# A change to a kernel

A Trainium2 kernel in Tile for eight cores. Each change is traced through the code before it is run; then its result is given, and at the end why.

## The reference

~~~python
import numpy as np
import jax
import jax.numpy as jnp
def _softmax(x, axis=-1):
    return jax.nn.softmax(x, axis=axis)
def _gelu(x):
    return jax.nn.gelu(x, approximate=True)
def _silu(x):
    return jax.nn.silu(x)
def _sigmoid(x):
    return jax.nn.sigmoid(x)
def _layernorm(x, axis=-1, eps=1e-05):
    m = jnp.mean(x, axis=axis, keepdims=True)
    v = jnp.var(x, axis=axis, keepdims=True)
    return (x - m) / jnp.sqrt(v + eps)
def _scatter_add(tgt, idx, src, axis=0):
    return tgt.at[idx].add(src)
def _segment_sum(src, seg, n):
    return jax.ops.segment_sum(src, seg, n)
kernel_name = 'mk_rec_standalone_d1_rec_r8_a2f685'
def setup_float32(seed: int=0):
    np.random.seed(seed)
    _w = jnp.asarray
    def _rec_inputs():
        import jax
        import jax.numpy as jnp
        _rk = jax.random.key(0)
        r_entity_idxs = jax.random.bernoulli(jax.random.fold_in(_rk, 1), 0.5, (1024, 12500)).astype(jnp.float32)
        return r_entity_idxs
    r_entity_idxs = _rec_inputs()
    def _L0_rec_setup():
        import jax, jax.numpy as jnp
        import numpy as np
        BATCH = 256
        N_ENTITIES = 12500
        LATENT = 128
        key = jax.random.key(0)
        k1, k2 = jax.random.split(key)
        entity_idxs = jax.random.randint(k1, (BATCH, N_ENTITIES), 0, 2).astype(jnp.float32)
        W = jax.random.normal(k2, (LATENT, N_ENTITIES), dtype=jnp.float32) * (1.0 / np.sqrt(N_ENTITIES))
        return {'entity_idxs': entity_idxs, 'W': W}
    _L0_rec_all = _L0_rec_setup()
    _L0_rec_in = {k: v for k, v in _L0_rec_all.items() if k in ('W',)}
    del _L0_rec_all
    return {'r_entity_idxs': r_entity_idxs, 'L0_rec_W': _L0_rec_in['W']}
def reference_float32(r_entity_idxs, L0_rec_W):
    import jax
    import jax.numpy as jnp
    def _L0_rec_ref(entity_idxs, W):
        import jax, jax.numpy as jnp
        import numpy as np
        BATCH = 256
        N_ENTITIES = 12500
        LATENT = 128
        entities = jnp.einsum('be,le->bl', entity_idxs, W)
        s = jnp.sum(entity_idxs, axis=1)
        s_safe = jnp.where(s != 0, s, 1.0)
        scale = jnp.where(s != 0, 1.0 / s_safe, 1.0)
        return entities * scale[:, None]
    y = _L0_rec_ref(r_entity_idxs, L0_rec_W)
    return y
_drawn_inputs = setup_float32
def setup_float32(seed=0):
    import zlib
    import numpy as np
    out = dict(_drawn_inputs(seed))
    spreads = {}
    factors = {}
    for name, (base, spread) in spreads.items():
        noise = np.random.default_rng([zlib.crc32(name.encode()), seed]).standard_normal(out[name].shape)
        drawn = base * np.exp(spread * noise) if base else spread * noise
        out[name] = jnp.asarray(drawn.astype(out[name].dtype))
    for name, factor in factors.items():
        out[name] = (out[name] * factor).astype(out[name].dtype)
    return out
def setup_inputs():
    return {k: jnp.asarray(v).astype(jnp.bfloat16) for k, v in setup_float32(0).items()}
def reference(**inputs):
    out = reference_float32(**{k: v.astype(jnp.float32) for k, v in inputs.items()})
    return jax.tree.map(lambda v: v.astype(jnp.bfloat16), out)
~~~

## The kernel

This version passes the check below.

~~~python
import concourse.bass as bass
from concourse import mybir
from concourse.libnrt import ArmIdentity
from concourse.masks import make_identity
from concourse.replica_groups import get_dma_mask_from_physical
BF = mybir.dt.bfloat16
F32 = mybir.dt.float32
U32 = mybir.dt.uint32
ALU = mybir.AluOpType
P = 128
E = 12500
CE = 1536
G = CE // 4
NB = 8
CB = G // 64
REM0 = 8 * CE
REM = E - REM0
LOADS = [(0, 4), (4, 8), (12, 4), (16, 4), (20, 4), (24, 4), (28, 4)]
POOL = {3: (2, 3)}
SETS = ((1, 0, 2, 5), (3, 4), (6, 7))
FIRST = (0, 4, 6)
REDUCER = {0: 1, 1: 2, 2: 7, 3: 4, 4: 5}
BLOCK = {r: k for k, r in REDUCER.items()}
LEFT = {0: (2, 5), 1: (1, 0), 2: (3, 4), 3: (6, 7)}
LEFT_OF = {k: r for r, ks in LEFT.items() for k in ks}
OWN = [k for k in range(NB) if k not in REDUCER]
HL = 64
GROUPS = [list(range(8))]
PE_, ACT_, POOL_, SP_, DVE_ = (
    mybir.EngineType.PE,
    mybir.EngineType.Activation,
    mybir.EngineType.Pool,
    mybir.EngineType.SP,
    mybir.EngineType.DVE,
)
def input_shard_spec():
    return {}
def kernel(tc, ins, outs):
    nc = tc.nc
    x, w, out = ins["r_entity_idxs"], ins["L0_rec_W"], outs[0]
    phys_of = {a.logical: a.pa for a in (ArmIdentity(k, n=128) for k in range(128))}
    def mask(src, dst):
        return get_dma_mask_from_physical(phys_of[src].phys, phys_of[dst].phys)
    def units(dst, ranks):
        return sum(mask(dst - dst % 8 + q, dst).bit_count() for q in ranks)
    with (
        tc.tile_pool(name="sb", bufs=1) as sb,
        tc.tile_pool(name="ps", bufs=1, space=bass.MemoryType.PSUM) as ps,
        tc.manual_schedule(engines={PE_, ACT_, DVE_, POOL_, SP_}),
    ):
        ident = sb.tile([P, P], BF, name="ident")
        wst = sb.tile([P, 4, G], BF, name="wst")
        wtr = sb.tile([P, CB, P], U32, name="wtr")
        wt1 = sb.tile([P, CB, 2, 129], BF, name="wt1")
        xst = [
            sb.tile([P, n, G], BF, name=f"xst{h0}") for h0, n in LOADS
        ]
        def staged(k):
            for t, (h0, n) in zip(xst, LOADS):
                if h0 <= 4 * k < h0 + n:
                    return t[:].rearrange("p (h u) e -> p u h e", h=4)[:, k - h0 // 4]
        xtr = [sb.tile([P, CB, P], U32, name=f"xtr{k}") for k in range(NB)]
        xl = sb.tile([P, 2, 256], BF, name="xl")
        wl = sb.tile([P, 256], BF, name="wl")
        xlt = sb.tile([P, 2, 2 * P], BF, name="xlt")
        wlt = sb.tile([P, 2, 129], BF, name="wlt")
        part = [sb.tile([P, 130], BF, name=f"part{k}") for k in range(NB)]
        recv1 = sb.tile([P, 9, 130], BF, name="recv1")
        recv2 = sb.tile([P, len(OWN) - 1, 9, 130], BF, name="recv2")
        r7 = sb.tile([P, 2, 9, HL], BF, name="r7")
        gotl = sb.tile([P, 2, 130], BF, name="gotl")
        s7 = sb.tile([P, 9], F32, name="s7")
        y = [sb.tile([P, len(b), P], BF, name=f"yq{q}") for q, b in enumerate(SETS)]
        y1 = sb.tile([P, P], BF, name="y1")
        pairs = sb.tile([P, 3, P], BF, name="pairs")
        gate = sb.tile([P, 2], U32, name="gate")
        small = sb.tile([P, 4, 2, 4], F32, name="small")
        part = [p[:] for p in part]
        for j, k in enumerate(OWN[:-1]):
            part[k] = recv2[:, j, 7, :]
        nc.vector.memset(wt1[:, :, :, 128:129], 1.0)
        nc.vector.memset(wlt[:, :, 128:129], 1.0)
        IH = ("i h", "h i", "h i")
        def place(k):
            return next((q, b.index(k)) for q, b in enumerate(SETS) if k in b)
        def rows(k, cols):
            q, t = place(k)
            n = len(SETS[q])
            v = x[FIRST[q] * P : (FIRST[q] + n) * P, cols]
            return v.rearrange(f"({IH[q]} t) e -> t i h e", h=4, t=n)[t]
        def load_piece(eng, r, k, j, h):
            eng.dma_start(
                out=xst[j][:, 4 * k + h - LOADS[j][0], :],
                in_=rows(k, slice(r * CE, (r + 1) * CE))[:, h, :].rearrange(
                    "i (g e) -> g i e", g=4
                ),
            )
        def load(eng, r, dst, src, groups=range(4)):
            for g in groups:
                c = r * CE + g * G
                eng.dma_start(
                    out=dst[32 * g : 32 * g + 32, :, :],
                    in_=src(slice(c, c + G)),
                )
        def load_block(eng, r, j, groups=range(4)):
            load(eng, r, xst[j][:], lambda c: rows(LOADS[j][0] // 4, c), groups)
        def load_left(eng, r):
            cols = slice(E - 256, E)
            if r in LEFT:
                q, t = place(LEFT[r][0])
                n = len(SETS[q])
                v = x[FIRST[q] * P : (FIRST[q] + n) * P, cols].rearrange("(p t) e -> p t e", t=n)
                eng.dma_start(out=xl[:], in_=v[:, t : t + 2, :])
            else:
                eng.dma_start(out=xl[0:1, 0, :], in_=x[0:1, cols])
        def pair(cols):
            return x[: 4 * P, cols].rearrange("(i s u) e -> u i s e", s=8, u=2)[0]
        for arm in tc.SwitchCoreId([SP_, POOL_], n=128):
            r = arm.logical % 8
            for h in range(LOADS[0][1]):
                load_piece(nc.gpsimd, r, 0, 0, h)
            n = P if r in LEFT else 1
            nc.gpsimd.dma_start(out=wl[0:n, :], in_=w[0:n, E - 256 : E])
            load(nc.sync, r, wst[:], lambda c: w[:, c].rearrange("(h i) e -> i h e", i=32))
            for j in range(1, len(LOADS) - 3):
                h0, n = LOADS[j]
                if n == 8:
                    load(nc.sync, r, xst[j][:], pair)
                else:
                    load_block(nc.sync, r, j, [g for g in range(4) if g not in POOL.get(j, ())])
                if n == 8:
                    load_left(nc.sync, r)
            for k, h in ((5, 0), (5, 1), (5, 2), (6, 1), (6, 3), (7, 0), (7, 2)):
                load_piece(nc.sync, r, k, k - 1, h)
        make_identity(nc, ident[:])
        def turn(dst, src, c0, c1):
            nc.vector.transpose(
                out=dst[:, :, c0:c1, :],
                in_=src[:, :, 64 * c0 : 64 * c1].bitcast(U32),
            )
        for c in range(0, CB, 2):
            turn(wtr[:].rearrange("p c (h i) -> p h c i", h=4), wst[:], c, c + 2)
            nc.scalar.copy(
                out=wt1[:, c : c + 2, :, 0:128].rearrange("p c t l -> p c l t"),
                in_=wtr[:, c : c + 2, :].bitcast(BF).rearrange("p c (l t) -> p c l t", t=2),
            )
        def keep_busy(acc, n):
            for _ in range(n):
                nc.tensor.matmul(
                    acc[:],
                    lhsT=wtr[:, CB - 1, 0:64].bitcast(BF),
                    rhs=wtr[:, CB - 2 : CB, :].bitcast(BF).rearrange("p c e -> p (c e)"),
                    start=True,
                    stop=True,
                )
        def evac(dst, acc):
            nc.scalar.copy(out=dst[:, 0:128], in_=acc[:, 0:128])
            nc.scalar.copy(out=dst.bitcast(F32)[:, 64:65], in_=acc[:, 128:129])
        def turns(k, sizes=(4,), cuts=((0, CB),)):
            t, h, dst = staged(k), 0, xtr[k][:].rearrange(f"p c ({IH[place(k)[0]]}) -> p h c i", h=4)
            for q, n in enumerate(sizes):
                for c0, c1 in cuts if q == len(sizes) - 1 else [(0, CB)]:
                    turn(dst[:, h : h + n], t[:, h : h + n, :], c0, c1)
                h += n
        def product(k, acc, l0=0, l1=129, cols=range(CB)):
            xb = xtr[k][:].bitcast(BF).rearrange("p c (b t) -> p c t b", t=2)
            for c in cols:
                for t in range(2):
                    nc.tensor.matmul(
                        acc[:, 0 : l1 - l0],
                        lhsT=xb[:, c, t, :],
                        rhs=wt1[:, c, t, l0:l1],
                        start=(c == 0 and t == 0),
                        stop=(c == CB - 1 and t == 1),
                    )
        sizes = [128, REM - 128]
        accr = ps.tile([P, 512], F32, name="accr")
        accl = ps.tile([P, 512], F32, name="accl")
        tp = accl[:].bitcast(BF).rearrange("p (q j e) -> p q j e", q=2, j=4)
        def left_turn():
            o = 256 - REM
            wp = accr[:, 384:512].bitcast(BF).rearrange("p (q e) -> p q e", q=2)
            for q, sz in enumerate(sizes):
                c = slice(o + q * P, o + q * P + sz)
                nc.tensor.transpose(wp[0:sz, q, :], wl[:, c], ident[:])
                for t in range(2):
                    nc.tensor.transpose(tp[0:sz, q, t, :], xl[:, t, c], ident[:])
            for q, sz in enumerate(sizes):
                nc.scalar.copy(out=wlt[0:sz, q, 0:128], in_=wp[0:sz, q, :])
                nc.scalar.copy(
                    out=xlt[0:sz, q, :], in_=tp[0:sz, q, 0:2, :].rearrange("p a e -> p (a e)")
                )
        def left(r):
            dsts = [accr[:, 129 * i : 129 * i + 129] for i in range(2)]
            for t, k in enumerate(LEFT[r]):
                for q, sz in enumerate(sizes):
                    nc.tensor.matmul(
                        dsts[t],
                        lhsT=xlt[0:sz, q, t * P : t * P + P],
                        rhs=wlt[0:sz, q, :],
                        start=q == 0,
                        stop=q == 1,
                    )
            for t, k in enumerate(LEFT[r]):
                src = dsts[t]
                if k == 7:
                    nc.scalar.copy(out=s7[:, 8:9], in_=src[:, 128:129])
                    for b in range(2):
                        nc.scalar.copy(out=r7[:, b, 8, :], in_=src[:, HL * b : HL * b + HL])
                elif k == 5:
                    evac(recv2[:, 0, 8, :], src)
                else:
                    evac(gotl[:, t, :], src)
        def fold(acc, srcs, n=P, start=False):
            for j, s in enumerate(srcs):
                nc.tensor.matmul(
                    acc[:, 0:n],
                    lhsT=ident[:],
                    rhs=s,
                    start=start and j == 0,
                    stop=j == len(srcs) - 1,
                    skip_group_check=True,
                )
        def sums(got):
            return got.bitcast(F32)[..., 64]
        def divisor(sm, parts):
            nc.vector.reduce_sum(out=sm[:, :, 0], in_=parts, axis=mybir.AxisListType.X)
            nc.vector.scalar_tensor_tensor(
                out=sm[:, :, 1],
                in0=sm[:, :, 0],
                scalar=0.0,
                in1=sm[:, :, 0],
                op0=ALU.is_equal,
                op1=ALU.add,
            )
            nc.vector.reciprocal(out=sm[:, :, 2], in_=sm[:, :, 1])
        with tc.collective(
            replica_groups=GROUPS, shared_outs=[recv1[:], recv2[:], r7[:], s7[:], y[0][:], y[1][:]], sems=7
        ) as cc:
            s1, s3a, s3b, s6near, s6far, s7a, s7b = cc.sems
            sent = [0] * 128
            def push(me, to, dst, src, sem):
                pa = phys_of[to]
                m = mask(me, to)
                sent[me] += m.bit_count()
                cc.remote_dma(
                    dst,
                    src,
                    remote_sem=sem,
                    local_sem=s6far,
                    dma_engine_mask=m,
                    pid=pa.pnc,
                    routing_id=pa.rid,
                )
            turns_of = [ps.tile([P, 512], F32, name=f"acct{j}") for j in range(2)]
            acc = [
                ps.tile([P, 512], F32, name=f"acc{k}") if k in OWN else turns_of[k % 2]
                for k in range(NB)
            ]
            acc7 = [ps.tile([P, 512], F32, name="acc7b"), acc[NB - 1]]
            def row_block(k):
                if k:
                    turns(k, (2, 2) if k == 5 else (4,))
                else:
                    turns(k, (1, 1, 1, 1), ((0, CB // 2), (CB // 2, CB)))
                product(k, acc[k])
                evac(part[k], acc[k])
            def to_reducer(me, k):
                r = REDUCER[k]
                if me % 8 == r:
                    nc.gpsimd.tensor_copy(recv1[:, r, :], part[k])
                else:
                    push(me, me - me % 8 + r, recv1[:, me % 8, :], part[k], s1)
            def peers(r):
                return [q for q in range(8) if q != r]
            keep_busy(acc[NB - 1], 4)
            row_block(0)
            row_block(1)
            for arm in tc.SwitchCoreId([POOL_], n=128):
                for j, groups in POOL.items():
                    load_block(nc.gpsimd, arm.logical % 8, j, groups)
                for k, h in ((5, 3), (6, 0), (6, 2), (7, 1), (7, 3)):
                    if k == 6 and h == 0:
                        nc.gpsimd.tensor_copy(gate[:], xtr[1][:, 0, 0:2])
                    load_piece(nc.gpsimd, arm.logical % 8, k, k - 1, h)
            for k in (2, 3, 4):
                turns(k)
            turns(5, (2, 2))
            turns(6, (2, 2), ((0, CB // 2), (CB // 2, CB)))
            turn7, t7 = xtr[7][:].rearrange(f"p c ({IH[place(7)[0]]}) -> p h c i", h=4), staged(7)
            for h0, h1, c0, c1 in (
                (0, 2, 0, CB),
                (2, 3, 0, 2),
                (3, 4, 0, 2),
                (2, 4, 2, 4),
                (2, 4, 4, CB),
            ):
                turn(turn7[:, h0:h1], t7[:, h0:h1, :], c0, c1)
            def last_block():
                product(7, acc7[1], HL, 129, range(2))
                product(7, acc7[0], 0, HL, range(2))
                product(7, acc7[1], HL, 129, range(2, CB))
                product(7, acc7[0], 0, HL, range(2, CB))
                nc.scalar.copy(out=s7[:, 7:8], in_=acc7[1][:, HL : HL + 1])
            def y_of(k):
                q, t = place(k)
                return y[q][:, t, :]
            def store(eng, q):
                eng.dma_start(
                    out=out[FIRST[q] * P : (FIRST[q] + len(SETS[q])) * P, :].rearrange(
                        "(p t) l -> p t l", p=P
                    ),
                    in_=y[q][:],
                )
            for arm in tc.SwitchCoreId([PE_, ACT_, DVE_, POOL_, SP_], n=128):
                me, r = arm.logical, arm.logical % 8
                base = me - r
                if r in LEFT:
                    left_turn()
                for k in (2, 3, 4, 5, 6):
                    product(k, acc[k])
                    evac(part[k], acc[k])
                    if k == 3 and r in LEFT:
                        left(r)
                if r:
                    last_block()
                    for b in (1, 0):
                        nc.scalar.copy(out=r7[:, b, 7, :], in_=acc7[b][:, 0:HL])
                if r in LEFT:
                    for t, k in enumerate(LEFT[r]):
                        if k in REDUCER:
                            push(me, base + REDUCER[k], recv1[:, 8, :], gotl[:, t, :], s1)
                        elif k == 6:
                            push(me, base, recv2[:, 1, 8, :], gotl[:, t, :], s6near)
                        elif k == 7:
                            push(me, base, s7[:, 8:9], s7[:, 8:9], s6near)
                            for b in range(2):
                                push(me, base, r7[:, b, 8, :], r7[:, b, 8, :], s6near)
                if not r:
                    nc.gpsimd.tensor_copy(gate[:].bitcast(BF)[:, 0:2], part[4][:, 0:2])
                for k in (4, 3, 0, 1, 2, 5, 6):
                    if k in REDUCER:
                        to_reducer(me, k)
                    elif r:
                        sem = s1 if k < 6 else s6far if r > 3 else s6near
                        push(me, base, recv2[:, OWN.index(k), r - 1, :], part[k], sem)
                if r:
                    push(me, base, s7[:, r - 1 : r], s7[:, 7:8], s7a)
                    for b in (1, 0):
                        push(me, base, r7[:, b, r - 1, :], r7[:, b, 7, :], s7a if b else s7b)
                if r in REDUCER.values():
                    cc.wait_inc(s1, units(me, peers(r) + [LEFT_OF[BLOCK[r]]]), acquire=[recv1[:]])
                    sm = small[:, 0, 0:1, :]
                    divisor(sm, sums(recv1[:].rearrange("p (n r) e -> p n r e", n=1)))
                    lo, hi = slice(0, HL), slice(HL, P)
                    fold(accr, [recv1[:, j, lo] for j in range(9)], HL, start=True)
                    nc.scalar.mul(y1[:, lo], accr[:, lo], sm[:, 0, 2:3])
                    fold(
                        acc[6], [recv1[:, j, hi] for j in range(9)], HL, start=True
                    )
                    nc.vector.tensor_scalar_mul(y1[:, hi], acc[6][:, 0:HL], sm[:, 0, 2:3])
                    for c in (lo, hi):
                        push(me, base, y_of(BLOCK[r])[:, c], y1[:, c], (s3a, s3b)[place(BLOCK[r])[0]])
                if not r:
                    last_block()
                    got = [recv2[:, 0, 0:7, :]]
                    cc.wait_inc(s1, units(me, peers(0)), acquire=got)
                    nc.vector.tensor_tensor(
                        out=pairs[:],
                        in0=recv2[:, 0, 0:3, 0:128],
                        in1=recv2[:, 0, 3:6, 0:128],
                        op=ALU.add,
                    )
                    fold(acc[5], [recv2[:, 0, j, 0:128] for j in (8, 6)])
                    fold(acc[5], [pairs[:, j, :] for j in range(3)])
                    sm = small[:, 0, 0:1, :]
                    divisor(sm, sums(recv2[:, 0:1]))
                    nc.scalar.mul(y_of(5), acc[5][:, 0:128], sm[:, 0, 2:3])
                    got = recv2[:, 1, :, :]
                    cc.wait_inc(
                        s6far,
                        units(me, [4, 5, 6, 7]) + sent[me],
                        acquire=[got[:, 3:7, :]],
                        block_collective=True,
                    )
                    fold(acc[6], [got[:, j, 0:128] for j in range(3, 7)])
                    near = [got[:, 0:3, :], got[:, 8, :], r7[:, :, 8, :], s7[:, 8:9]]
                    cc.wait_inc(s6near, units(me, [1, 2, 3, 3, 3, 3, 3]), acquire=near)
                    for b in (1, 0):
                        fold(acc7[b], [r7[:, b, 8, :]], HL)
                    fold(acc[6], [got[:, j, 0:128] for j in (8, 0, 1, 2)])
                    sm = small[:, 1, 0:1, :]
                    divisor(sm, sums(recv2[:, 1:2]))
                    nc.scalar.mul(y_of(6), acc[6][:, 0:128], sm[:, 0, 2:3])
                    cc.wait_inc(s7a, 2 * units(me, peers(0)), acquire=[r7[:, 1, 0:7, :], s7[:, 0:7]])
                    fold(acc7[1], [r7[:, 1, j, :] for j in range(7)], HL)
                    sm = small[:, 2, 0:1, :]
                    divisor(sm, s7[:].rearrange("p (n r) -> p n r", n=1))
                    nc.vector.tensor_scalar_mul(y_of(7)[:, HL:P], acc7[1][:, 0:HL], sm[:, 0, 2:3])
                    cc.wait_inc(s7b, units(me, peers(0)), acquire=[r7[:, 0, 0:7, :]])
                    fold(acc7[0], [r7[:, 0, j, :] for j in range(7)], HL)
                    nc.scalar.mul(y_of(7)[:, 0:HL], acc7[0][:, 0:HL], sm[:, 0, 2:3])
                    near = [y_of(k) for k in range(3)]
                    cc.wait_inc(s3a, 2 * units(me, [1, 2, 7]), acquire=near)
                    store(nc.sync, 0)
                    cc.wait_inc(s3b, 2 * units(me, [4, 5]), acquire=[y[1][:]])
                    store(nc.gpsimd, 1)
                    store(nc.scalar, 2)
                if r:
                    cc.wait_inc(s6far, sent[me], block_collective=True)
~~~

## The check

Each version is built for the chip and then run in the instruction-level simulator with its race detector on. The run must end, and the outputs must be finite and agree with the reference within bounds. A version can fail by a data race, a semaphore race, a deadlock, NaN or inf, wrong values, a read of memory that it has not written, or a refusal by the build. The simulator fills memory that was never written with NaN and refuses most reads of bytes that still belong to an earlier tile. Tile gives a tile its slot at its first write; tiles of one tag take their slots in the order in which the code first writes them, while other ready work may be reordered; a deadlock over slots is found when the kernel is built.

## Change 1, to the kernel above

~~~diff
--- before.py
+++ after.py
@@ -322,6 +322,10 @@
                     evac(part[k], acc[k])
                     if k == 3 and r in LEFT:
                         left(r)
+                lo, hi = slice(0, HL), slice(HL, P)
+                if r in LEFT and r in BLOCK:
+                    cc.wait_inc(s1, units(me, peers(r) + [LEFT_OF[BLOCK[r]]]), acquire=[recv1[:]])
+                    fold(accr, [recv1[:, j, lo] for j in range(9)], HL, start=True)
                 if r:
                     last_block()
                     for b in (1, 0):
@@ -349,11 +353,12 @@
                     for b in (1, 0):
                         push(me, base, r7[:, b, r - 1, :], r7[:, b, 7, :], s7a if b else s7b)
                 if r in REDUCER.values():
-                    cc.wait_inc(s1, units(me, peers(r) + [LEFT_OF[BLOCK[r]]]), acquire=[recv1[:]])
+                    if r not in LEFT:
+                        cc.wait_inc(s1, units(me, peers(r) + [LEFT_OF[BLOCK[r]]]), acquire=[recv1[:]])
                     sm = small[:, 0, 0:1, :]
                     divisor(sm, sums(recv1[:].rearrange("p (n r) e -> p n r e", n=1)))
-                    lo, hi = slice(0, HL), slice(HL, P)
-                    fold(accr, [recv1[:, j, lo] for j in range(9)], HL, start=True)
+                    if r not in LEFT:
+                        fold(accr, [recv1[:, j, lo] for j in range(9)], HL, start=True)
                     nc.scalar.mul(y1[:, lo], accr[:, lo], sm[:, 0, 2:3])
                     fold(
                         acc[6], [recv1[:, j, hi] for j in range(9)], HL, start=True
~~~

### Trace

1. The hunks in order.
Hunk 1 adds, after the products of blocks 2 to 6 and before `last_block()`, the names `lo, hi`. Under `r in LEFT and r in BLOCK` it also adds a `cc.wait_inc(s1, ...)` acquiring all of `recv1`, and nine matmuls into `accr[:, 0:64]` reading `recv1[:, 0..8, 0:64]`.
Hunk 2 leaves the old wait and the old `lo` fold only for reducers outside `LEFT`. The divisor, the `hi` fold and the pushes of `y1` stay where they were.
No tile, pool tag or shape changes.

2. Which ranks take the new branch? `BLOCK` inverts `REDUCER` to {1:0, 2:1, 7:2, 4:3, 5:4}. `LEFT` has keys 0, 1, 2, 3. The intersection is ranks 1 and 2; ranks 4, 5 and 7 keep the old path. Each reducer still waits once on `s1`, and the expected total is unchanged. `lo` and `hi` are now bound on every arm before use, so no name is missing.

3. Is the early `accr` use legal? `left(r)` ran at k == 3, writing `accr[:, 0:258]`, and its results were copied out by ACT (`evac(gotl[:, t, :], src)`). The fold's first matmul has `start=True`. The Trainium skill's PSUM page says such a matmul clears the bits of the whole bank on the written quadrants, not the data. Nothing later accumulates on the leftovers, and ACT reads of `accr` precede the fold in the code, so tracked dependencies order them. `last_block()` uses `acc7`, other tiles. This closes without a fault.

4. What does rank 1's wait count? `peers(1)` is 0, 2, 3, 4, 5, 6, 7. `BLOCK[1]` is 0 and `LEFT_OF[0]` is 1, since `LEFT[1] = (1, 0)`. So the list is seven peers plus rank 1 itself: the eighth share is an increment that rank 1 makes on its own `s1`.

5. Where is that increment issued? In `if r in LEFT: for t, k in enumerate(LEFT[r])`, with t = 1, k = 0: `push(me, base + REDUCER[k], recv1[:, 8, :], gotl[:, t, :], s1)` targets base + 1. That line now stands after the wait, after `last_block()` and after the `r7` copies. Before the change the wait stood below every such push. `tc.manual_schedule` lists all five engines, so the printed order is what each follows. The wait cannot be met until a later line runs, and its missing share is `units(1, [1])`.

6. Can the later push run while the wait stands? Its source `gotl` is ready from k == 3, so data does not hold it. The engines that `cc.wait_inc` and `cc.remote_dma` occupy are not printed. If they share a queue, the push never issues. The push also names `recv1[:, 8, :]`, which the wait acquires and the fold reads at j = 8; if that destination is tracked as local, it queues behind the fold, which is the same cycle. If neither holds, the push could pass.

7. Rank 2 on the same lines: `BLOCK[2]` is 1, `LEFT_OF[1]` is 1. It waits for peers and for rank 1's leftover of block 1, pushed at t = 0 behind rank 1's wait. Rank 1 needs rank 2's `part[0]`, pushed by `to_reducer(me, 0)` behind rank 2's own wait. With waits that hold the pushes, ranks 1 and 2 block each other as well, even apart from the self-push.

8. Who writes the reducer's own slot? `to_reducer` does `nc.gpsimd.tensor_copy(recv1[:, r, :], part[k])` on k == 0 for rank 1 and k == 1 for rank 2. That line is now after the fold, which reads `recv1[:, 1, 0:64]` (rank 2: `recv1[:, 2, 0:64]`). No earlier line writes that slot and no peer pushes into it. The tracked order is read, then write. If the wait were passed, the fold would read unwritten bytes, NaN in the simulator.

9. Correction to step 6's scope: with the wait on another queue, Pool's copy is held by the fold, but rank 1's pushes of the leftovers and of blocks 4 and 3 precede it, and rank 2 pushes block 0 before its copy of block 1. The copy alone therefore closes no cycle; the stall rests on the wait-before-push order.

10. Remaining places: ranks 4, 5 and 7 are unchanged, and `divisor` and the `hi` fold read `recv1` after the copy. Rank 0 waits for `s3a` from ranks 1 and 2, so it starves with them.

11. Weighing: the version is broken either way. The wait by rank 1 for its own later push is met first and points to a hang. The read of the unwritten slot lies behind that wait and is the fallback. Forecast: deadlock.

Verdict before the run: it deadlocks (chance of passing: 3 in 100).

### Result

The version read memory that it had not written, or went out of bounds.

~~~text
concourse.bass_interp.WorkerFailure: Worker process crashed during simulation: 2 (exit code 1)
Worker 2 raised RuntimeError: Attempt to read data for sbuf tensor recv1_133 (id: 34) accessed memory that's uninitialized
~~~

## Trying a fix

Step 8 found it: worker 2 is rank 1, `recv1_133` is `recv1`, and the early fold reads `recv1[:, 1, 0:64]` before `to_reducer(me, 0)` writes it. A repair must put that copy and the sends ahead of the wait, since `acquire=[recv1[:]]` would also hold a later copy.

~~~diff
--- before.py
+++ after.py
@@ -324,11 +324,4 @@
                         left(r)
                 lo, hi = slice(0, HL), slice(HL, P)
-                if r in LEFT and r in BLOCK:
-                    cc.wait_inc(s1, units(me, peers(r) + [LEFT_OF[BLOCK[r]]]), acquire=[recv1[:]])
-                    fold(accr, [recv1[:, j, lo] for j in range(9)], HL, start=True)
-                if r:
-                    last_block()
-                    for b in (1, 0):
-                        nc.scalar.copy(out=r7[:, b, 7, :], in_=acc7[b][:, 0:HL])
                 if r in LEFT:
                     for t, k in enumerate(LEFT[r]):
@@ -349,5 +342,11 @@
                         sem = s1 if k < 6 else s6far if r > 3 else s6near
                         push(me, base, recv2[:, OWN.index(k), r - 1, :], part[k], sem)
+                if r in LEFT and r in BLOCK:
+                    cc.wait_inc(s1, units(me, peers(r) + [LEFT_OF[BLOCK[r]]]), acquire=[recv1[:]])
+                    fold(accr, [recv1[:, j, lo] for j in range(9)], HL, start=True)
                 if r:
+                    last_block()
+                    for b in (1, 0):
+                        nc.scalar.copy(out=r7[:, b, 7, :], in_=acc7[b][:, 0:HL])
                     push(me, base, s7[:, r - 1 : r], s7[:, 7:8], s7a)
                     for b in (1, 0):
~~~

Ranks 1 and 2 now fill their own slot and issue every `s1` push before the wait is declared, and the fold still precedes `last_block()` on the tensor engine. No count or space changes. The new risk is a cycle through the `s7a` and `s7b` pushes, which now follow the wait; they name neither `recv1` nor `s1`, and no `s1` share depends on block 7, so it weighs little. Chance of passing: 88 in 100.

The patched version passed the check.

The run confirms that the read fault is gone and that no fault hidden behind it shows in the check; the patched version was not run on a chip. The patch cures the fault and gives up nothing of the change: the early fold still precedes `last_block()`. "A repair must put that copy and the sends ahead of the wait" asks too much: the own copy has to precede the fold, and no run shows that the sends must move. Nor is the order of the `s7a` and `s7b` pushes a new risk of the patch: in change 1 they already stood below the wait of ranks 1 and 2.

## Why change 1 failed

The deciding rule is a settled fact: by default `cc.wait_inc` holds no engine; it orders this core's later accesses of the `acquire=` buffers. Its count covers pushed shares, not a reducer's own slot, which a local copy fills. Before the change the `to_reducer` loop stood above the `lo` fold, so the tracked order was write, then read.

A chip (not run) would sum stale SBUF bytes into the first 64 columns of blocks 0 and 1: wrong values.

The trace in hindsight. Step 8 had the fault: "No earlier line writes that slot and no peer pushes into it." Step 11 ranked it behind a hang that does not exist. Step 6 is where the ranking went wrong: it left open whether the wait and the push "share a queue", and step 11 then treated the stall as met first. The default wait occupies no queue. The code hints at this, since `block_collective=True` is written only on the `s6far` waits.

Step 7's mutual block, step 9's "the stall rests on the wait-before-push order" and step 10's starving rank 0 all fall with it. Step 6's second route is not borne out either: for k = 0 `base + REDUCER[k]` is rank 1 itself, but nothing printed shows that the push is held by the local fold. The patched version places these pushes above the wait, so its pass does not test that route. Step 4's count is right.

In the failing version the slot's read precedes its only writer in the tracked order, whatever the wait does. That certainty should have outranked a stall resting on unprinted behaviour.

To carry over. When a change hoists a read of a gather buffer, list the writer of every slot, the core's own local copy included, and see that a local writer still stands above the read, since the semaphore count covers only pushed shares. A default `cc.wait_inc` holds no engine and orders later accesses of its `acquire=` buffers, so its place alone does not hold up later pushes of the same arm that read none of those buffers.
